# A change to a kernel

A Trainium2 kernel in raw Bass. Each change is traced through the code before it is run; then its result is given, and at the end why.

## The inputs

From the reference program:

~~~python
kernel_name = 'mk_cond_resid_d4_seqx_r4_8ca259'
~~~

The reference program's inputs, by name, type and shape:

~~~text
x: float32 [64, 64, 512]
itok_B_0_3: int32 [64]
itok_B_0_6: int32 [64]
itok_B_0_7: int32 [64]
itok_B_1_198: int32 [64]
L0_cond_W_base: float32 [512, 512]
L0_cond_Wt: float32 [512, 512]
L0_cond_A: float32 [4, 16, 512]
L0_cond_B_w: float32 [4, 512, 16]
L0_cond_Wp: float32 [512, 512]
L0_cond_scaling: float32 [4]
L1_cond_W: float32 [512, 512]
L1_cond_A: float32 [8, 16, 512]
L1_cond_Bm: float32 [8, 512, 16]
L1_cond_scalings: float32 [8]
L2_cond_weights: float32 [8, 64, 64]
L3_cond_weights: float32 [200, 64, 64]
~~~

## The kernel

This version passes the check below.

~~~python
from contextlib import ExitStack
import concourse.bass as bass
from concourse import mybir
ALU = mybir.AluOpType
ACT = mybir.ActivationFunctionType
F32 = mybir.dt.float32
F32R = mybir.dt.float32r
I32 = mybir.dt.int32
PART = 128
BATCH = 64
SEQ = 64
D = 512
RANK = 16
E0 = 4
E1 = 8
E2 = 8
E3 = 200
KC = D // PART
PAIRS = BATCH * SEQ // PART
QUAD = 4
QUADS = PAIRS // QUAD
R0 = E0 * RANK
R1 = E1 * RANK
EF = E0 * E1
ZR = 4 * RANK
def wait(eng, sem, value):
    if not isinstance(value, int) or value > 0:
        eng.wait_ge(sem, value)
def build(nc, x, e0_ids, e1_ids, e2_ids, e3_ids, w_base, w_t, a0, b0, w_p, s0, w1, a1, b1, s1, w2, w3, out):
    ctx = ExitStack()
    with ctx:
        def sb(name, shape, dt=F32, of=ctx):
            return of.enter_context(nc.sbuf_tensor(name, shape, dt))
        def sem(name):
            return ctx.enter_context(nc.semaphore(name))
        v_table = nc.dram_tensor("v_table", [R0 + R1, D], F32, kind="Internal").ap()
        ident = sb("ident", [PART, PART])
        ident2 = sb("ident2", [PART, SEQ])
        fold = sb("fold", [PART, R0], F32R)
        owner = sb("owner", [PART, E1])
        owner0 = sb("owner0", [PART, E0])
        ids = sb("ids", [PART, 4, BATCH], I32)
        code_part = sb("code_part", [1, 3, BATCH], I32)
        ef_code = sb("ef_code", [1, PAIRS], I32)
        g_code = sb("g_code", [1, QUADS], I32)
        lane = sb("lane", [PART, PAIRS], I32)
        lane64 = sb("lane64", [PART, PAIRS], I32)
        w3_rows = sb("w3_rows", [PART, PAIRS], I32)
        is_e2 = sb("is_e2", [PART, 2])
        is_e = sb("is_e", [PART, 1])
        row_shift = sb("row_shift", [PART, 1])
        ef_ids = sb("ef_ids", [PART, 3, BATCH])
        v_rows = sb("v_rows", [PART, 2, QUADS], I32)
        first = ExitStack()
        w1_sb = sb("w1_sb", [PART, KC, D], of=first)
        wp_sb = sb("wp_sb", [PART, KC, D], of=first)
        first.close()
        g01 = sb("g01", [PART, 2, KC, D], F32R)
        second = ExitStack()
        wb_sb = sb("wb_sb", [PART, KC, D], of=second)
        wt_sb = sb("wt_sb", [PART, KC, D], of=second)
        second.close()
        u_sel = [sb(f"u_sel{n}", [PART, KC, 2, ZR // 2]) for n in range(2)]
        v_sel = sb("v_sel", [PART, 2, D])
        o_sb = sb("o_sb", [PART, QUAD, D])
        y_all = [sb(f"y_all{n}", [PART, KC, PART]) for n in range(2)]
        third = ExitStack()
        wpT = sb("wpT", [PART, 2, KC, D], F32R, of=third)
        third.close()
        yy = [sb(f"yy{u}", [PART, KC, 2, PART], F32R) for u in range(QUAD)]
        wt = sb("wt", [PART, 2, KC, D], F32R)
        wb = sb("wb", [PART, 2, KC, D], F32R)
        g1 = sb("g1", [PART, 2, KC, D], F32R)
        a0_sb = sb("a0_sb", [R0, D])
        a1_sb = sb("a1_sb", [PART, D])
        b0_sb = sb("b0_sb", [PART, E0, KC, RANK])
        b1_sb = sb("b1_sb", [PART, E1, KC, RANK])
        s0_sb = sb("s0_sb", [PART, E0])
        s1_sb = sb("s1_sb", [PART, E1])
        w2_sb = sb("w2_sb", [PART, E2 // 2, SEQ])
        b0_by = sb("b0_by", [PART, 2, KC, E0, RANK], F32R)
        b0_now = sb("b0_now", [PART, KC, E0, RANK])
        b1_by = sb("b1_by", [PART, KC, E1, RANK])
        a0T = sb("a0T", [PART, 2, KC, R0], F32R)
        a1T = sb("a1T", [PART, 2, KC, R1], F32R)
        v0 = sb("v0", [R0, D])
        v0T = sb("v0T", [PART, 2, KC, 2, R0], F32R)
        u0T = sb("u0T", [PART, D], F32R)
        gu1T = sb("gu1T", [PART, D])
        gu1 = sb("gu1", [PART, KC, E1, RANK])
        v1 = sb("v1", [PART, D])
        cross_all = sb("cross_all", [PART, E1, E0, RANK])
        cross = sb("cross", [PART, 2, EF * RANK], F32R)
        v0g1 = sb("v0g1", [R0, D])
        u_tab = sb("u_tab", [PART, KC, E0 + EF, RANK])
        w2T = sb("w2T", [PART, E2, SEQ])
        w3_all = sb("w3_all", [PART, PAIRS, SEQ])
        p_now = sb("p_now", [PART, QUAD, SEQ])
        w2_sel = sb("w2_sel", [PART, QUAD, SEQ])
        w3_now = sb("w3_now", [PART, QUAD, SEQ])
        x_raw = sb("x_raw", [PART, QUAD, D])
        z = sb("z", [PART, 2, SEQ])
        y_ps = ctx.enter_context(nc.psum_tensor("y_ps", [PART, 2, D], F32))
        o_ps = [ctx.enter_context(nc.psum_tensor(f"o_ps{n}", [PART, D], F32)) for n in range(QUAD)]
        z_ps = ctx.enter_context(nc.psum_tensor("z_ps", [PART, D], F32))
        p_ps = ctx.enter_context(nc.psum_tensor("p_ps", [PART, D], F32))
        bank = [y_ps[:, 0, :], p_ps[:, :], y_ps[:, 1, :], o_ps[2][:, :],
                o_ps[0][:, :], o_ps[1][:, :], z_ps[:, :], o_ps[3][:, :]]
        ones_set = sem("ones_set")
        ident_set = sem("ident_set")
        ident2_set = sem("ident2_set")
        ids_in, e3_in = sem("ids_in"), sem("e3_in")
        a1_in = sem("a1_in")
        w1_in = [sem(f"w1_in{k}") for k in range(KC)]
        wb_in = [sem(f"wb_in{k}") for k in range(KC)]
        a0_in, wt_in = sem("a0_in"), sem("wt_in")
        wp_in = [sem(f"wp_in{h}") for h in range(2)]
        wt_split = sem("wt_split")
        b0_in, b1_in, w2_in = sem("b0_in"), sem("b1_in"), sem("w2_in")
        w3_in = [sem(f"w3_in{n}") for n in range(3)]
        w1_plus, wb_plus = sem("w1_plus"), sem("wb_plus")
        b_scaled = sem("b_scaled")
        w3_plus = sem("w3_plus")
        setup_ps = sem("setup_ps")
        setup_act = sem("setup_act")
        setup_dve = sem("setup_dve")
        table_out = sem("table_out")
        iota_set, code_step, code_set, rows_set = sem("iota_set"), sem("code_step"), sem("code_set"), sem("rows_set")
        v_rows_set = sem("v_rows_set")
        w2_placed = sem("w2_placed")
        p_done, p_set = sem("p_done"), sem("p_set")
        x_in = [sem(f"x_in{h}") for h in range(2)]
        y_done, yh_set, yl_set = sem("y_done"), sem("yh_set"), sem("yl_set")
        yf_set = sem("yf_set")
        u_placed = sem("u_placed")
        z_done, z_set = sem("z_done"), sem("z_set")
        v_in = sem("v_in")
        v_done = sem("v_done")
        o_done, o_set, o_set_dve = sem("o_done"), sem("o_set"), sem("o_set_dve")
        o_out = [sem(f"o_out{h}") for h in range(2)]
        x_rows = x.rearrange("(n b) s d -> n (b s) d", b=2).rearrange("n p d -> p n d")
        out_rows = out.rearrange("(n b) s d -> n (b s) d", b=2).rearrange("n p d -> p n d")
        w3_flat = w3.rearrange("e c d -> (e c) d")
        ORDER = {"g1_0": 0, "g1_1": 1, "g1_2": 2, "g1_3": 3, "wpT_0": 0, "wpT_1": 1, "wpT_2": 2, "wpT_3": 3,
                 "a1T": 0, "w2T": 1, "a0T": 2, "v0": 3, "v0T": 0, "v1": 1, "gu1T": 2, "cross": 3,
                 "v0g1": 0, "u0T": 1, "gu1": 0, "u0": 3, "up_0": 0, "up_1": 3, "up_2": 2, "up_3": 1,
                 "g01_0": 6, "g01_1": 4, "g01_2": 5, "g01_3": 7}
        ACT_STEPS = ["g1_0", "wb_high_0", "g1_1", "wb_high_1", "g1_2", "g1_3", "b0_high", "wb_high_2", "wb_high_3",
                     "wpT_0", "wpT_1", "wpT_2", "wpT_3", "a1T", "a0T", "wt_high", "v0", "v0T", "v1",
                     "gu1T", "cross_high", "v0g1", "u0T", "gu1", "u0",
                     "g01_0", "g01_1", "g01_2", "g01_3"]
        DVE_STEPS = ["g1_0", "wb_low_0", "g1_1", "wb_low_1", "g1_2", "g1_3", "b0_low", "wb_low_2", "wb_low_3",
                     "wpT_0", "wpT_1", "wpT_2", "wpT_3", "a1T", "w2T_0", "w2T", "a0T",
                     "v0T", "cross", "cross_low", "u0T",
                     "up_0", "up_1", "up_2", "up_3",
                     "g01_0", "g01_1", "g01_2", "g01_3"]
        ACT_DONE = {name: n + 1 for n, name in enumerate(ACT_STEPS)}
        DVE_DONE = {name: n + 1 for n, name in enumerate(DVE_STEPS)}
        place = {name: n for n, name in enumerate(ORDER)}
        def y_of(u):
            return y_ps[:, :, D // 2 * (u % 2):D // 2 * (u % 2) + D // 2].rearrange("p b (k t) -> p b k t", k=KC)
        def z_rows(u, b):
            at = SEQ // 2 * (2 * (u % 2) + (b + u // 2) % 2)
            return slice(at, at + SEQ // 2)
        def next_half(i, h):
            return i + (h + 1) // 2, (h + 1) % 2
        def bank_of(name):
            return bank[ORDER[name]]
        block = ctx.enter_context(nc.Block())
        @block.sync
        def _(sp):
            w1_rows = w1.rearrange("(c p) d -> p c d", p=PART)
            wb_rows = w_base.rearrange("(c p) d -> p c d", p=PART)
            wp_rows = w_p.rearrange("(c p) d -> p c d", p=PART)
            def load_wb(k):
                sp.dma_start(wb_sb[:, k, :], wb_rows[:, k, :]).then_inc(wb_in[k], 16)
            for c in range(KC):
                sp.dma_start(w1_sb[:, c, :], w1_rows[:, c, :]).then_inc(w1_in[c], 16)
            for k in range(2):
                load_wb(k)
            for h in range(2):
                sp.dma_start(wp_sb[:, 2 * h:2 * h + 2, :], wp_rows[:, 2 * h:2 * h + 2, :]).then_inc(wp_in[h], 16)
            sp.dma_start(b0_sb[:, :, :, :], b0.rearrange("e (p s) r -> p e s r", s=KC)).then_inc(b0_in, 16)
            for k in range(2, KC):
                load_wb(k)
            sp.dma_start(ids[:, 3, :], e3_ids.partition_broadcast(PART)).then_inc(e3_in, 16)
            sp.dma_start(a1_sb[:, :], a1.rearrange("f r d -> (f r) d")).then_inc(a1_in, 16)
            sp.dma_start(wt_sb[:, :, :], w_t.rearrange("(c p) d -> p c d", p=PART)).then_inc(wt_in, 16)
            sp.dma_start(w2_sb[:, :, :], w2.rearrange("(n g) c d -> (g c) n d", g=2)).then_inc(w2_in, 16)
            sp.dma_start(a0_sb[:, :], a0.rearrange("e r d -> (e r) d")).then_inc(a0_in, 16)
            sp.dma_start(b1_sb[:, :, :, :], b1.rearrange("e (p s) r -> p e s r", s=KC)).then_inc(b1_in, 16)
            def load(i, h):
                wait(sp, y_done, QUAD * (i - 1) + 2 * h + 2)
                sp.dma_start(x_raw[:, 2 * h:2 * h + 2, :],
                             x_rows[:, bass.ds(QUAD * i + 2 * h, 2), :]).then_inc(x_in[h], 16)
            def store_last(u):
                sp.wait_ge(o_set if u % 2 == 0 else o_set_dve, 2 * (QUADS - 1) + u // 2 + 1)
                sp.dma_start(out_rows[:, PAIRS - QUAD + u, :], o_sb[:, u, :]).then_inc(o_out[u // 2], 16)
            def store(i, h):
                sp.wait_ge(o_set, 2 * i + h + 1)
                sp.wait_ge(o_set_dve, 2 * i + h + 1)
                sp.dma_start(out_rows[:, bass.ds(QUAD * i + 2 * h, 2), :],
                             o_sb[:, 2 * h:2 * h + 2, :]).then_inc(o_out[h], 16)
            for h in range(2):
                load(0, h)
            sp.wait_ge(setup_act, ACT_DONE["v1"])
            sp.dma_start(v_table[R0:, :], v1[:, :]).then_inc(table_out, 16)
            sp.wait_ge(setup_act, ACT_DONE["v0g1"])
            sp.dma_start(v_table[0:R0, :], v0g1[:, :]).then_inc(table_out, 16)
            load(1, 0)
            load(1, 1)
            load(2, 0)
            def turn(i, loads=2):
                for h in range(2):
                    store(i - 1, h)
                    if loads > h:
                        load(i + 1 + h, 1 - h)
            with sp.Fori(1, QUADS - 2) as i:
                turn(i)
            turn(QUADS - 2, 1)
            turn(QUADS - 1, 0)
            for u in range(QUAD):
                store_last(u)
            for h in range(2):
                sp.wait_ge(o_out[h], 16 * (QUADS - 1) + 32)
        @block.gpsimd
        def _(pool):
            nc.gpsimd.memset(ident[:, :], 0.0).then_inc(ones_set, 1)
            nc.gpsimd.iota(lane[:, :], pattern=[[0, PAIRS]], base=0, channel_multiplier=1).then_inc(iota_set, 1)
            nc.gpsimd.memset(owner[:, :], 1.0).then_inc(ones_set, 1)
            pool.wait_ge(ones_set, 2)
            nc.gpsimd.affine_select(out=ident[:, :], in_=ident[:, :], compare_op=ALU.not_equal, fill=1.0,
                                    base=0, pattern=[[-1, PART]], channel_multiplier=1).then_inc(ident_set, 1)
            nc.gpsimd.affine_select(out=owner[:, :], in_=owner[:, :], compare_op=ALU.is_ge, fill=0.0,
                                    base=0, pattern=[[-RANK, E1]], channel_multiplier=1).then_inc(ones_set, 1)
            pool.wait_ge(ones_set, 3)
            nc.gpsimd.affine_select(out=owner[:, :], in_=owner[:, :], compare_op=ALU.is_ge, fill=0.0,
                                    base=RANK - 1, pattern=[[RANK, E1]], channel_multiplier=-1).then_inc(ident_set, 1)
            def gather_w3(pairs):
                for j in pairs:
                    pool.indirect_dma_start(
                        out=w3_all[:, j, :], out_offset=None, in_=w3_flat,
                        in_offset=bass.IndirectOffsetOnAxis(ap=w3_rows[:, j:j + 1], axis=0)
                    ).then_inc(w3_in[min(j // QUAD, 2)], 16)
            def fetch_v(i):
                wait(pool, v_done, 2 * QUAD * i)
                for h in range(2):
                    pool.indirect_dma_start(
                        out=v_sel[:, h, :], out_offset=None, in_=v_table,
                        in_offset=bass.IndirectOffsetOnAxis(ap=v_rows[:, h, i:i + 1], axis=0)
                    ).then_inc(v_in, 16)
            def place_u(i, u):
                code = pool.value_load(ef_code[0:1, bass.ds(QUAD * i + u, 1)], min_val=0, max_val=(E0 * E1) ** 2 - 1)
                for b in range(2):
                    for part, e in ((0, (code >> (5 * b)) & (E0 - 1)), (1, ((code >> (5 * b)) & (EF - 1)) + E0)):
                        nc.gpsimd.tensor_copy(
                            u_sel[u % 2][:, :, b, RANK * part:RANK * part + RANK],
                            u_tab[:, :, bass.ds(e, 1), :].rearrange("p k a r -> p k (a r)")
                        ).then_inc(u_placed, 1)
            def plus_wb(k):
                pool.wait_ge(wb_in[k], 16)
                blk = wb_sb[:, k, PART * k:PART * k + PART]
                nc.gpsimd.tensor_tensor(blk, blk, ident[:, :], ALU.add).then_inc(wb_plus, 1)
            for c in range(KC):
                pool.wait_ge(w1_in[c], 16)
                blk = w1_sb[:, c, PART * c:PART * c + PART]
                nc.gpsimd.tensor_tensor(blk, blk, ident[:, :], ALU.add).then_inc(w1_plus, 1)
            for k in range(2):
                plus_wb(k)
            for k in range(2, KC):
                plus_wb(k)
            pool.wait_ge(rows_set, 1)
            gather_w3(range(0, QUAD))
            pool.wait_ge(setup_act, ACT_DONE["wt_high"])
            nc.gpsimd.tensor_tensor(wt[:, 1, :, :], wt_sb[:, :, :], wt[:, 0, :, :].bitcast(F32),
                                    ALU.subtract).then_inc(wt_split, 1)
            gather_w3(range(QUAD, 2 * QUAD))
            pool.wait_ge(wt_split, 1)
            pool.wait_ge(setup_dve, DVE_DONE["wb_low_3"])
            pool.wait_ge(code_set, 1)
            pool.wait_ge(setup_act, ACT_DONE["u0"])
            pool.wait_ge(setup_dve, DVE_DONE["up_3"])
            for u in range(2):
                place_u(0, u)
            pool.wait_ge(table_out, 32)
            pool.wait_ge(v_rows_set, 4)
            fetch_v(0)
            for i in range(QUADS):
                for h in range(2):
                    to, part = next_half(i, h)
                    if to < QUADS:
                        if h == 0 and i > 0:
                            fetch_v(i)
                        pool.wait_ge(z_done, 2 * i + h + 1)
                        for u in range(2 * part, 2 * part + 2):
                            place_u(to, u)
                    if h == 0 and i < QUADS - 2:
                        pool.wait_ge(w3_plus, i + 2)
                        gather_w3(range(QUAD * (i + 2), QUAD * (i + 3)))
        @block.scalar
        def _(act):
            def read(name, dst, src):
                act.wait_ge(setup_ps, place[name] + 1)
                nc.scalar.activation(dst, src, ACT.Copy).then_inc(setup_act, 1)
            def high(dst, src):
                nc.scalar.activation(dst, src, ACT.Copy).then_inc(setup_act, 1)
            sc = nc.scalar
            sc.dma_start(s0_sb[:, :], s0.partition_broadcast(PART)).then_inc(b0_in, 16)
            sc.dma_start(s1_sb[:, :], s1.partition_broadcast(PART)).then_inc(b1_in, 16)
            for n, t in enumerate((e0_ids, e1_ids, e2_ids)):
                rows = PART if n < 2 else 1
                sc.dma_start(ids[0:rows, n, :], t.partition_broadcast(rows)).then_inc(ids_in, 16)
            def high_wb(k):
                act.wait_ge(wb_plus, k + 1)
                high(wb[:, 0, k, :], wb_sb[:, k, :])
            def read_g1(k):
                read(f"g1_{k}", g1[:, 0, k, :], bank_of(f"g1_{k}"))
            for k in range(2):
                read_g1(k)
                high_wb(k)
            for k in range(2, KC):
                read_g1(k)
            act.wait_ge(b_scaled, 1)
            high(b0_by[:, 0, :, :, :], b0_now[:, :, :, :])
            for k in range(2, KC):
                high_wb(k)
            for s in range(KC):
                read(f"wpT_{s}", wpT[:, 0, s, :], bank_of(f"wpT_{s}"))
            read("a1T", a1T[:, 0, :, :].rearrange("p k r -> p (k r)"), bank_of("a1T"))
            read("a0T", a0T[:, 0, :, :].rearrange("p k r -> p (k r)"), bank_of("a0T")[:, 0:KC * R0])
            act.wait_ge(wt_in, 16)
            high(wt[:, 0, :, :], wt_sb[:, :, :])
            read("v0", v0[:, :], bank_of("v0")[0:R0, :])
            read("v0T", v0T[:, 0, :, :, :], bank_of("v0T")[:, 0:KC * R0].rearrange("p (k r) -> p k r", k=KC)
                 .unsqueeze(2).to_broadcast([PART, KC, 2, R0]))
            read("v1", v1[:, :].rearrange("p (n s) -> p s n", s=KC),
                 bank_of("v1").rearrange("p (s n) -> p s n", s=KC))
            read("gu1T", gu1T[:, :], bank_of("gu1T"))
            act.wait_ge(setup_dve, DVE_DONE["cross"])
            high(cross[:, 0, :], cross_all[:, :, :, :].rearrange("p f e r -> p (f e r)"))
            read("v0g1", v0g1[:, :], bank_of("v0g1")[0:R0, :])
            read("u0T", u0T[0:R0, :], bank_of("u0T")[0:R0, :])
            read("gu1", gu1[:, :, :, :].rearrange("p k f r -> p (k f r)"), bank_of("gu1"))
            def high_y(i, u):
                act.wait_ge(yf_set, QUAD * i + u + 1)
                wait(act, o_done, QUAD * (i - 1) + u + 1)
                nc.scalar.activation(yy[u][:, :, 0, :], y_all[u % 2][:, :, :], ACT.Copy).then_inc(yh_set, 1)
            def copy_p(i):
                act.wait_ge(p_done, 2 * QUAD * (i + 1))
                wait(act, y_done, QUAD * i)
                nc.scalar.activation(p_now[:, :, :], p_ps[:, 0:QUAD * SEQ].rearrange("p (n d) -> p n d", d=SEQ),
                                     ACT.Copy).then_inc(p_set, 1)
            def copy_z(i, h):
                act.wait_ge(z_done, 2 * i + h + 1)
                wait(act, v_done, 2 * QUAD * i)
                nc.scalar.activation(z[:, h, :], z_ps[:, 0:SEQ], ACT.Copy).then_inc(z_set, 1)
            def copy_out(i, u, done=2 * QUAD):
                act.wait_ge(v_done, 2 * QUAD * i + done)
                wait(act, o_out[u // 2], 16 * i)
                nc.scalar.activation(o_sb[:, u, :], o_ps[u][:, :], ACT.Copy).then_inc(o_set, 1)
            def turn(i, first=False):
                if not first:
                    for u in (0, 2):
                        copy_out(i - 1, u)
                copy_z(i, 0)
                if not first:
                    copy_p(i + 1)
                for u in range(2, QUAD):
                    high_y(i, u)
                copy_z(i, 1)
                if first:
                    copy_p(1)
                for u in range(2):
                    high_y(i + 1, u)
            read("u0", u_tab[:, :, 0:E0, :].rearrange("p k e r -> p k (e r)"),
                 bank_of("u0")[:, 0:KC * R0].rearrange("p (k r) -> p k r", k=KC))
            copy_p(0)
            for t in range(KC):
                read(f"g01_{t}", g01[:, 0, t, :], bank_of(f"g01_{t}"))
            for u in range(2):
                high_y(0, u)
            turn(0, first=True)
            with act.Fori(1, QUADS - 1) as i:
                turn(i)
            for u in (0, 2):
                copy_out(QUADS - 2, u)
            copy_z(QUADS - 1, 0)
            for u in range(2, QUAD):
                high_y(QUADS - 1, u)
            copy_z(QUADS - 1, 1)
            for u in (0, 2):
                copy_out(QUADS - 1, u, QUAD if u < 2 else 2 * QUAD)
        @block.vector
        def _(dve):
            def link(ins):
                steps[0] += 1
                ins.then_inc(code_step, 1)
                dve.wait_ge(code_step, steps[0])
            steps = [0]
            def find_w3_rows():
                dve.wait_ge(e3_in, 16)
                dve.wait_ge(iota_set, 1)
                for b in range(2):
                    half = slice(SEQ * b, SEQ * b + SEQ)
                    link(nc.vector.tensor_scalar(lane64[half, :], lane[half, :], float(-SEQ * b), None, ALU.add))
                    last = nc.vector.scalar_tensor_tensor(
                        out=w3_rows[half, :], in0=ids[half, 3, :].rearrange("p (j b) -> p b j", b=2)[:, b],
                        scalar=float(SEQ), in1=lane64[half, :], op0=ALU.mult, op1=ALU.add)
                    if b == 0:
                        link(last)
                last.then_inc(rows_set, 1)
            def find_row_shift():
                dve.wait_ge(iota_set, 1)
                even = owner[:, :].rearrange("p (j two) -> p two j", two=2)[:, 0]
                link(nc.vector.tensor_tensor(is_e2[:, :], even[:, 0:2], even[:, 2:4], ALU.add))
                link(nc.vector.tensor_tensor(is_e[:, :], is_e2[:, 0:1], is_e2[:, 1:2], ALU.add))
                for g in range(4):
                    rows = slice(2 * RANK * g, 2 * RANK * g + 2 * RANK)
                    link(nc.vector.scalar_tensor_tensor(
                        out=row_shift[rows, :], in0=is_e[rows, :], scalar=float(RANK - R0), in1=lane[rows, 0:1],
                        op0=ALU.mult, op1=ALU.add))
                    link(nc.vector.tensor_scalar(row_shift[rows, :], row_shift[rows, :],
                                                 float(R0 - RANK - 2 * RANK * g), None, ALU.add))
            def find_v_rows():
                link(nc.vector.tensor_tensor(ef_ids[:, 0, :], ids[:, 0, :], ids[:, 1, :], ALU.subtract))
                link(nc.vector.tensor_tensor(ef_ids[:, 1, :], ef_ids[:, 0, :],
                                             is_e[:, :].to_broadcast([PART, BATCH]), ALU.mult))
                link(nc.vector.tensor_tensor(ef_ids[:, 2, :], ef_ids[:, 1, :], ids[:, 1, :], ALU.add))
                for g in range(4):
                    rows = slice(2 * RANK * g, 2 * RANK * g + 2 * RANK)
                    step = 5 - 2 * (g % 2)
                    pick = ef_ids[rows, 2, :].rearrange("p (i c) -> p c i", i=QUADS)[:, g:g + step + 1:step]
                    nc.vector.scalar_tensor_tensor(
                        out=v_rows[rows, :, :], in0=pick, scalar=float(RANK),
                        in1=row_shift[rows, :].unsqueeze(2).to_broadcast([2 * RANK, 2, QUADS]),
                        op0=ALU.mult, op1=ALU.add).then_inc(v_rows_set, 1)
            def scale(n, b_in, b_sb, b_by, s_sb):
                dve.wait_ge(b_in, 32)
                nc.vector.tensor_tensor(b_by[:, :, :, :].rearrange("p s e r -> p e s r"), b_sb[:, :, :, :],
                                        s_sb[:, :].unsqueeze(2).unsqueeze(3).to_broadcast([PART, n, KC, RANK]),
                                        ALU.mult).then_inc(b_scaled, 1)
            def read(name, dst, src, in1, op):
                dve.wait_ge(setup_ps, place[name] + 1)
                nc.vector.tensor_tensor(dst, src, in1, op).then_inc(setup_dve, 1)
            def low(dst, src, high, ready):
                dve.wait_ge(setup_act, ACT_DONE[ready])
                nc.vector.tensor_tensor(dst, src, high.bitcast(F32), ALU.subtract).then_inc(setup_dve, 1)
            def read_low(name, dst, src, high):
                dve.wait_ge(setup_act, ACT_DONE[name])
                read(name, dst, src, high.bitcast(F32), ALU.subtract)
            def low_wb(k):
                low(wb[:, 1, k, :], wb_sb[:, k, :], wb[:, 0, k, :], f"wb_high_{k}")
            def low_g1(k):
                read_low(f"g1_{k}", g1[:, 1, k, :], bank_of(f"g1_{k}"), g1[:, 0, k, :])
            dve.wait_ge(ident_set, 2)
            for b in range(2):
                half = slice(SEQ * b, SEQ * b + SEQ)
                nc.vector.tensor_copy(ident2[half, :], ident[half, half]).then_inc(ident2_set, 1)
                nc.vector.tensor_copy(fold[half, :], ident[half, half]).then_inc(ident2_set, 1)
            nc.vector.tensor_tensor(owner0[:, :], owner[:, 0:E0], owner[:, E0:], ALU.add).then_inc(ident2_set, 1)
            find_row_shift()
            for k in range(2):
                low_g1(k)
                low_wb(k)
            for k in range(2, KC):
                low_g1(k)
            scale(E0, b0_in, b0_sb, b0_now, s0_sb)
            low(b0_by[:, 1, :, :, :], b0_now[:, :, :, :], b0_by[:, 0, :, :, :], "b0_high")
            for k in range(2, KC):
                low_wb(k)
            find_w3_rows()
            for s in range(KC):
                read_low(f"wpT_{s}", wpT[:, 1, s, :], bank_of(f"wpT_{s}"), wpT[:, 0, s, :])
            read_low("a1T", a1T[:, 1, :, :].rearrange("p k r -> p (k r)"), bank_of("a1T"),
                     a1T[:, 0, :, :].rearrange("p k r -> p (k r)"))
            scale(E1, b1_in, b1_sb, b1_by, s1_sb)
            w2_bank = bank_of("w2T")[0:SEQ, :].rearrange("p (g c) -> p g c", c=SEQ)
            eye = ident[0:SEQ, 0:SEQ].unsqueeze(1).to_broadcast([SEQ, E2, SEQ])
            for b in range(2):
                read("w2T", w2T[SEQ * b:SEQ * b + SEQ, :, :], w2_bank, eye, ALU.add)
            read_low("a0T", a0T[:, 1, :, :].rearrange("p k r -> p (k r)"), bank_of("a0T")[:, 0:KC * R0],
                     a0T[:, 0, :, :].rearrange("p k r -> p (k r)"))
            read_low("v0T", v0T[:, 1, :, :, :], bank_of("v0T")[:, 0:KC * R0].rearrange("p (k r) -> p k r", k=KC)
                     .unsqueeze(2).to_broadcast([PART, KC, 2, R0]), v0T[:, 0, :, :, :])
            dve.wait_ge(ids_in, 48)
            link(nc.vector.scalar_tensor_tensor(out=code_part[:, 0, :], in0=ids[0:1, 1, :], scalar=float(E0),
                                                in1=ids[0:1, 0, :], op0=ALU.mult, op1=ALU.add))
            ef = code_part[:, 0, :].rearrange("p (j b) -> p b j", b=2)
            link(nc.vector.scalar_tensor_tensor(out=ef_code[:, :], in0=ef[:, 1], scalar=float(E0 * E1),
                                                in1=ef[:, 0], op0=ALU.mult, op1=ALU.add))
            src, step_of = ids[0:1, 2, :], float(E2)
            for to in (code_part[:, 1, 0:BATCH // 2], code_part[:, 2, 0:BATCH // 4], g_code[:, :]):
                two = src.rearrange("p (j b) -> p b j", b=2)
                last = nc.vector.scalar_tensor_tensor(out=to, in0=two[:, 1], scalar=step_of, in1=two[:, 0],
                                                      op0=ALU.mult, op1=ALU.add)
                src, step_of = to, step_of * step_of
                if to.shape[1] > QUADS:
                    link(last)
            last.then_inc(code_set, 1)
            dve.wait_ge(ident2_set, 5)
            read("cross", cross_all[:, :, :, :],
                 bank_of("cross")[:, 0:R1].rearrange("p (f r) -> p f r", r=RANK)
                 .unsqueeze(2).to_broadcast([PART, E1, E0, RANK]),
                 owner0[:, :].unsqueeze(1).unsqueeze(3).to_broadcast([PART, E1, E0, RANK]), ALU.mult)
            low(cross[:, 1, :], cross_all[:, :, :, :].rearrange("p f e r -> p (f e r)"), cross[:, 0, :], "cross_high")
            def copy_y(i, u):
                dve.wait_ge(y_done, QUAD * i + u // 2 * 2 + 2)
                wait(dve, z_done, 2 * i + u // 2)
                wait(dve, yl_set, QUAD * i + u - 1)
                nc.vector.tensor_copy(y_all[u % 2][:, :, :].rearrange("p k (b t) -> p b k t", b=2),
                                      y_of(u)).then_inc(yf_set, 1)
            def low_y(i, u):
                dve.wait_ge(yh_set, QUAD * i + u + 1)
                wait(dve, o_done, QUAD * (i - 1) + u + 1)
                nc.vector.tensor_tensor(yy[u][:, :, 1, :], y_all[u % 2][:, :, :],
                                        yy[u][:, :, 0, :].bitcast(F32), ALU.subtract).then_inc(yl_set, 1)
            def add_w3(i):
                if isinstance(i, int) and i < 2:
                    dve.wait_ge(w3_in[i], 16 * QUAD)
                else:
                    dve.wait_ge(w3_in[2], 16 * QUAD * (i - 1))
                wait(dve, p_done, 2 * QUAD * i)
                nc.vector.tensor_tensor(w3_now[:, :, :], w3_all[:, bass.ds(QUAD * i, QUAD), :], ident2[:, :].unsqueeze(1).to_broadcast([PART, QUAD, SEQ]),
                                        ALU.add).then_inc(w3_plus, 1)
            def load_g(i):
                return dve.value_load(g_code[0:1, bass.ds(i, 1)], min_val=0, max_val=E2 ** (2 * QUAD) - 1)
            def place_w2(i):
                wait(dve, p_done, 2 * QUAD * i)
                code = load_g(i)
                for u in range(QUAD):
                    for b in range(2):
                        g = (code >> (3 * (2 * u + b))) & (E2 - 1)
                        rows = slice(SEQ * b, SEQ * b + SEQ)
                        nc.vector.tensor_copy(w2_sel[rows, u, :],
                                              w2T[rows, bass.ds(g, 1), :].rearrange("p a c -> p (a c)")
                                              ).then_inc(w2_placed, 1)
            def copy_out(i, u, done=2 * QUAD):
                dve.wait_ge(v_done, 2 * QUAD * i + done)
                wait(dve, o_out[u // 2], 16 * i)
                nc.vector.tensor_copy(o_sb[:, u, :], o_ps[u][:, :]).then_inc(o_set_dve, 1)
            def pass_y(i, h):
                for u in range(2 * h, 2 * h + 2):
                    copy_y(i, u)
                for u in range(2 * h, 2 * h + 2):
                    low_y(i, u)
            def turn(i, first=False, ahead=True, more=True):
                if not first:
                    for u in (1, 3):
                        copy_out(i - 1, u)
                pass_y(i, 1)
                if ahead:
                    place_w2(i + 2)
                if more:
                    pass_y(i + 1, 0)
                if ahead:
                    add_w3(i + 2)
            add_w3(0)
            dve.wait_ge(setup_dve, DVE_DONE["w2T"])
            dve.wait_ge(code_set, 1)
            place_w2(0)
            read_low("u0T", u0T[R0:, :], bank_of("u0T")[0:R0, :], u0T[0:R0, :])
            dve.wait_ge(setup_act, ACT_DONE["gu1"])
            for k in range(KC):
                read(f"up_{k}", u_tab[:, k, E0:, :].rearrange("p (f e) r -> p f e r", f=E1),
                     bank_of(f"up_{k}").rearrange("p (f e r) -> p f e r", f=E1, e=E0),
                     gu1[:, k, :, :].unsqueeze(2).to_broadcast([PART, E1, E0, RANK]), ALU.add)
            find_v_rows()
            for t in range(KC):
                read_low(f"g01_{t}", g01[:, 1, t, :], bank_of(f"g01_{t}"), g01[:, 0, t, :])
            pass_y(0, 0)
            add_w3(1)
            place_w2(1)
            turn(0, first=True)
            with dve.Fori(1, QUADS - 2) as i:
                turn(i)
            turn(QUADS - 2, ahead=False)
            turn(QUADS - 1, ahead=False, more=False)
            for u in (1, 3):
                copy_out(QUADS - 1, u, 2 * (u + 1))
        @block.tensor
        def _(pe):
            def free_bank(name):
                last = None
                for before in list(ORDER)[:place[name]]:
                    if ORDER[before] == ORDER[name]:
                        last = before
                if last in ACT_DONE:
                    pe.wait_ge(setup_act, ACT_DONE[last])
                if last in DVE_DONE:
                    pe.wait_ge(setup_dve, DVE_DONE[last])
            def mm(dst, lhsT, rhs, start, stop):
                return nc.tensor.matmul(dst, lhsT, rhs, start=start, stop=stop)
            def product(dst, lhsT, rhs, chunks=KC):
                for k in range(chunks):
                    for a, b in ((0, 0), (0, 1), (1, 0)):
                        last = mm(dst, lhsT(a, k), rhs(b, k), k == 0 and a == b == 0, k == chunks - 1 and a == 1)
                return last
            def flip(name, src, chunks, rows=PART):
                for k in range(chunks):
                    last = nc.tensor.transpose(bank_of(name)[:, rows * k:rows * k + rows],
                                               src[:, PART * k:PART * k + PART], ident[0:rows, 0:rows])
                last.then_inc(setup_ps, 1)
            def g01_step(k):
                pe.wait_ge(setup_dve, max(DVE_DONE[f"g1_{k}"], DVE_DONE[f"wb_low_{k}"]))
                for t in range(KC):
                    for a, b in ((0, 0), (0, 1), (1, 0)):
                        last = mm(bank_of(f"g01_{t}"), wb[:, a, k, PART * t:PART * t + PART], g1[:, b, k, :],
                                  k == 0 and a == b == 0, k == KC - 1 and a == 1)
                    if k == KC - 1:
                        last.then_inc(setup_ps, 1)
            def keep_warm(count):
                for _ in range(count):
                    nc.tensor.transpose(o_ps[3][:, 0:PART], ident[:, :], ident[:, :])
            pe.wait_ge(ident_set, 1)
            keep_warm(16)
            for c in range(KC):
                pe.wait_ge(w1_plus, c + 1)
                for k in range(KC):
                    last = nc.tensor.transpose(bank_of(f"g1_{k}")[:, PART * c:PART * c + PART],
                                               w1_sb[:, c, PART * k:PART * k + PART], ident[:, :])
                    if c == KC - 1:
                        last.then_inc(setup_ps, 1)
            g01_step(0)
            g01_step(1)
            for s in range(KC):
                free_bank(f"wpT_{s}")
                for h in range(2):
                    pe.wait_ge(wp_in[h], 16)
                    for o in range(2 * h, 2 * h + 2):
                        last = nc.tensor.transpose(bank_of(f"wpT_{s}")[:, PART * o:PART * o + PART],
                                                   wp_sb[:, o, s::KC], ident[:, :])
                last.then_inc(setup_ps, 1)
            pe.wait_ge(a1_in, 16)
            free_bank("a1T")
            flip("a1T", a1_sb, KC)
            pe.wait_ge(w2_in, 16)
            free_bank("w2T")
            for n in range(E2 // 2):
                last = nc.tensor.transpose(bank_of("w2T")[0:SEQ, PART * n:PART * n + PART],
                                           w2_sb[:, n, :], ident[:, :])
            last.then_inc(setup_ps, 1)
            pe.wait_ge(a0_in, 16)
            free_bank("a0T")
            flip("a0T", a0_sb, KC, R0)
            free_bank("v0")
            pe.wait_ge(setup_dve, DVE_DONE["b0_low"])
            for s in range(KC):
                pe.wait_ge(setup_dve, DVE_DONE[f"wpT_{s}"])
                for a, b in ((0, 0), (0, 1), (1, 0)):
                    last = mm(bank_of("v0")[0:R0, :], b0_by[:, a, s, :, :].rearrange("p e r -> p (e r)"),
                              wpT[:, b, s, :], s == 0 and a == b == 0, s == KC - 1 and a == 1)
            last.then_inc(setup_ps, 1)
            free_bank("v0T")
            pe.wait_ge(setup_act, ACT_DONE["v0"])
            flip("v0T", v0, KC, R0)
            free_bank("v1")
            pe.wait_ge(b_scaled, 2)
            for s in range(KC):
                last = nc.tensor.transpose(bank_of("v1")[:, PART * s:PART * s + PART],
                                           b1_by[:, s, :, :].rearrange("p e r -> p (e r)"), ident[:, :])
            last.then_inc(setup_ps, 1)
            free_bank("gu1T")
            pe.wait_ge(setup_dve, DVE_DONE["a1T"])
            product(bank_of("gu1T"), lambda a, k: a1T[:, a, k, :], lambda b, k: wb[:, b, k, :]).then_inc(setup_ps, 1)
            free_bank("cross")
            pe.wait_ge(setup_dve, DVE_DONE["v0T"])
            product(bank_of("cross")[:, 0:R1], lambda a, k: v0T[:, a, k, :, :].rearrange("p t r -> p (t r)"),
                    lambda b, k: a1T[:, b, k, :]).then_inc(setup_ps, 1)
            free_bank("v0g1")
            pe.wait_ge(setup_dve, DVE_DONE["g1_3"])
            product(bank_of("v0g1")[0:R0, :], lambda a, k: v0T[:, a, k, 0, :],
                    lambda b, k: g1[:, b, k, :]).then_inc(setup_ps, 1)
            free_bank("u0T")
            pe.wait_ge(setup_dve, DVE_DONE["a0T"])
            pe.wait_ge(wt_split, 1)
            product(bank_of("u0T")[0:R0, :], lambda a, k: a0T[:, a, k, :],
                    lambda b, k: wt[:, b, k, :]).then_inc(setup_ps, 1)
            def token_ready(i):
                pe.wait_ge(w2_placed, 2 * QUAD * (i + 1))
                pe.wait_ge(w3_plus, i + 1)
                wait(pe, p_set, i)
            def token_mix(i):
                for u in range(QUAD):
                    for b in range(2):
                        rows = slice(SEQ * b, SEQ * b + SEQ)
                        mm(p_ps[rows, SEQ * u:SEQ * u + SEQ], w2_sel[rows, u, :], w3_now[rows, u, :],
                           True, True).then_inc(p_done, 1)
            def mix_ready(i, h):
                pe.wait_ge(x_in[h], 16 * (i + 1))
                pe.wait_ge(p_set, i + 1)
            def mix(h):
                for u in range(2 * h, 2 * h + 2):
                    for k in range(KC):
                        for half in range(2):
                            to = slice(SEQ * half, SEQ * half + SEQ)
                            col = D // 2 * (u % 2) + SEQ * k
                            d = PART * k + SEQ * half
                            for b in range(2):
                                rows = slice(SEQ * b, SEQ * b + SEQ)
                                last = mm(y_ps[to, b, col:col + SEQ], x_raw[rows, u, d:d + SEQ], p_now[rows, u, :],
                                          True, True)
                    last.then_inc(y_done, 1)
            def apply(i, u, ready=None):
                wait(pe, o_set if u % 2 == 0 else o_set_dve, 2 * (i - 1) + u // 2 + 1)
                pe.wait_ge(yl_set, QUAD * i + u + 1)
                for k in range(KC):
                    mm(o_ps[u][:, :], yy[u][:, k, 0, :], g01[:, 0, k, :], k == 0, False)
                    mm(o_ps[u][:, :], yy[u][:, k, 0, :], g01[:, 1, k, :], False, False)
                    if k == KC - 1 and ready is not None:
                        ready()
                    last = mm(o_ps[u][:, :], yy[u][:, k, 1, :], g01[:, 0, k, :], False, False)
                last.then_inc(o_done, 1)
            def close_ready(i, h):
                pe.wait_ge(z_set, 2 * i + h + 1)
                pe.wait_ge(v_in, 16 * 2 * (i + 1))
            def close(us):
                for u in us:
                    for b in range(2):
                        rows, to = z_rows(u, b), slice(SEQ * b, SEQ * b + SEQ)
                        mm(o_ps[u][to, :], z[rows, u // 2, :], v_sel[rows, u // 2, :], False, True).then_inc(v_done, 1)
            def reduce_ready(i, h):
                pe.wait_ge(yf_set, QUAD * i + 2 * h + 2)
                pe.wait_ge(u_placed, 4 * (QUAD * i + 2 * h + 2))
                wait(pe, z_set, 2 * i + h)
            def reduce(h):
                for k in range(KC):
                    for u in range(2 * h, 2 * h + 2):
                        for b in range(2):
                            done = mm(z_ps[z_rows(u, b), 0:SEQ], u_sel[u % 2][:, k, b, :],
                                      y_all[u % 2][:, k, SEQ * b:SEQ * b + SEQ], k == 0, k == KC - 1)
                done.then_inc(z_done, 1)
            def turn(i, first=False, last=False):
                reduce_ready(i, 0)
                if not first and not last:
                    token_ready(i + 1)
                reduce(0)
                if not first and not last:
                    token_mix(i + 1)
                apply(i, 0, lambda: mix_ready(i, 1))
                mix(1)
                apply(i, 1, (lambda: close_ready(i, 0)) if last else None)
                if last:
                    close(range(0, 2))
                reduce_ready(i, 1)
                if first:
                    token_ready(1)
                reduce(1)
                if first:
                    token_mix(1)
                apply(i, 2, None if last else lambda: mix_ready(i + 1, 0))
                if not last:
                    mix(0)
                apply(i, 3, lambda: close_ready(i, 1))
                close(range(2 if last else 0, QUAD))
            free_bank("gu1")
            pe.wait_ge(setup_act, ACT_DONE["gu1T"])
            flip("gu1", gu1T, KC)
            free_bank("u0")
            pe.wait_ge(setup_dve, DVE_DONE["u0T"])
            pe.wait_ge(ident2_set, 5)
            for k in range(KC):
                last = mm(bank_of("u0")[:, R0 * k:R0 * k + R0], u0T[:, PART * k:PART * k + PART], fold[:, :], True, True)
            last.then_inc(setup_ps, 1)
            pe.wait_ge(setup_dve, DVE_DONE["cross_low"])
            for k in range(KC):
                free_bank(f"up_{k}")
                for b in range(2):
                    last = mm(bank_of(f"up_{k}"), u0T[:, PART * k:PART * k + PART], cross[:, b, :], b == 0, b == 1)
                last.then_inc(setup_ps, 1)
            g01_step(2)
            pe.wait_ge(setup_dve, DVE_DONE["up_3"])
            token_ready(0)
            token_mix(0)
            g01_step(3)
            mix_ready(0, 0)
            mix(0)
            pe.wait_ge(setup_dve, DVE_DONE["g01_3"])
            turn(0, first=True)
            with pe.Fori(1, QUADS - 1) as i:
                turn(i)
            turn(QUADS - 1, last=True)
_INS = ['x', 'itok_B_0_3', 'itok_B_0_6', 'itok_B_0_7', 'itok_B_1_198',
        'L0_cond_W_base', 'L0_cond_Wt', 'L0_cond_A', 'L0_cond_B_w', 'L0_cond_Wp', 'L0_cond_scaling',
        'L1_cond_W', 'L1_cond_A', 'L1_cond_Bm', 'L1_cond_scalings', 'L2_cond_weights', 'L3_cond_weights']
def kernel(**inputs):
    import numpy as _np
    import concourse.bacc as _bacc
    from concourse import mybir as _mybir
    from concourse.bass_utils import run_bass_kernel_spmd as _run
    nc = _bacc.Bacc("TRN2", target_bir_lowering=False, num_devices=1)
    arrays, args = {}, []
    for name in _INS:
        a = _np.ascontiguousarray(inputs[name])
        arrays[f"in_{name}_dram"] = a
        args.append(nc.dram_tensor(f"in_{name}_dram", a.shape, _mybir.dt.from_np(a.dtype), kind="ExternalInput").ap())
    args.append(nc.dram_tensor("out_dram", (BATCH, SEQ, D), F32, kind="ExternalOutput").ap())
    build(nc, *args)
    r = _run(nc, [arrays], core_ids=[0])
    return r.results[0]["out_dram"]
~~~

## The check

Each version is built for the chip and then run in the instruction-level simulator with its race detector on. The run must end, and the outputs must be finite and agree with the reference within bounds. A version can fail by a data race, a semaphore race, a deadlock, NaN or inf, wrong values, a read of memory that it has not written, or a refusal by the build. The simulator fills memory that was never written with NaN and refuses most reads of bytes that still belong to an earlier tile.

## Change 1, to the kernel above

~~~diff
--- before.py
+++ after.py
@@ -141,10 +141,10 @@
         x_rows = x.rearrange("(n b) s d -> n (b s) d", b=2).rearrange("n p d -> p n d")
         out_rows = out.rearrange("(n b) s d -> n (b s) d", b=2).rearrange("n p d -> p n d")
         w3_flat = w3.rearrange("e c d -> (e c) d")
-        ORDER = {"g1_0": 0, "g1_1": 1, "g1_2": 2, "g1_3": 3, "wpT_0": 0, "wpT_1": 1, "wpT_2": 2, "wpT_3": 3,
-                 "a1T": 0, "w2T": 1, "a0T": 2, "v0": 3, "v0T": 0, "v1": 1, "gu1T": 2, "cross": 3,
-                 "v0g1": 0, "u0T": 1, "gu1": 0, "u0": 3, "up_0": 0, "up_1": 3, "up_2": 2, "up_3": 1,
-                 "g01_0": 6, "g01_1": 4, "g01_2": 5, "g01_3": 7}
+        ORDER = {"g1_0": 0, "g1_1": 1, "g1_2": 2, "g1_3": 6, "wpT_0": 0, "wpT_1": 1, "wpT_2": 2, "wpT_3": 6,
+                 "a1T": 0, "w2T": 1, "a0T": 2, "v0": 6, "v0T": 0, "v1": 1, "gu1T": 2, "cross": 6,
+                 "v0g1": 0, "u0T": 1, "gu1": 0, "u0": 6, "up_0": 1, "up_1": 6, "up_2": 2, "up_3": 0,
+                 "g01_0": 4, "g01_1": 5, "g01_2": 3, "g01_3": 7}
         ACT_STEPS = ["g1_0", "wb_high_0", "g1_1", "wb_high_1", "g1_2", "g1_3", "b0_high", "wb_high_2", "wb_high_3",
                      "wpT_0", "wpT_1", "wpT_2", "wpT_3", "a1T", "a0T", "wt_high", "v0", "v0T", "v1",
                      "gu1T", "cross_high", "v0g1", "u0T", "gu1", "u0",
@@ -363,22 +363,20 @@
                     for u in (0, 2):
                         copy_out(i - 1, u)
                 copy_z(i, 0)
-                if not first:
-                    copy_p(i + 1)
+                copy_p(i + 1)
                 for u in range(2, QUAD):
                     high_y(i, u)
                 copy_z(i, 1)
-                if first:
-                    copy_p(1)
                 for u in range(2):
                     high_y(i + 1, u)
             read("u0", u_tab[:, :, 0:E0, :].rearrange("p k e r -> p k (e r)"),
                  bank_of("u0")[:, 0:KC * R0].rearrange("p (k r) -> p k r", k=KC))
             copy_p(0)
+            high_y(0, 0)
             for t in range(KC):
                 read(f"g01_{t}", g01[:, 0, t, :], bank_of(f"g01_{t}"))
-            for u in range(2):
-                high_y(0, u)
+                if t == 0:
+                    high_y(0, 1)
             turn(0, first=True)
             with act.Fori(1, QUADS - 1) as i:
                 turn(i)
@@ -497,6 +495,7 @@
                 if to.shape[1] > QUADS:
                     link(last)
             last.then_inc(code_set, 1)
+            find_v_rows()
             dve.wait_ge(ident2_set, 5)
             read("cross", cross_all[:, :, :, :],
                  bank_of("cross")[:, 0:R1].rearrange("p (f r) -> p f r", r=RANK)
@@ -564,12 +563,17 @@
                 read(f"up_{k}", u_tab[:, k, E0:, :].rearrange("p (f e) r -> p f e r", f=E1),
                      bank_of(f"up_{k}").rearrange("p (f e r) -> p f e r", f=E1, e=E0),
                      gu1[:, k, :, :].unsqueeze(2).to_broadcast([PART, E1, E0, RANK]), ALU.add)
-            find_v_rows()
-            for t in range(KC):
+            def low_g01(t):
                 read_low(f"g01_{t}", g01[:, 1, t, :], bank_of(f"g01_{t}"), g01[:, 0, t, :])
-            pass_y(0, 0)
+            place_w2(1)
             add_w3(1)
-            place_w2(1)
+            for u in range(2):
+                copy_y(0, u)
+            low_y(0, 0)
+            low_g01(0)
+            low_y(0, 1)
+            for t in range(1, KC):
+                low_g01(t)
             turn(0, first=True)
             with dve.Fori(1, QUADS - 2) as i:
                 turn(i)
@@ -700,10 +704,12 @@
                                 last = mm(y_ps[to, b, col:col + SEQ], x_raw[rows, u, d:d + SEQ], p_now[rows, u, :],
                                           True, True)
                     last.then_inc(y_done, 1)
-            def apply(i, u, ready=None):
+            def apply(i, u, ready=None, first=False):
                 wait(pe, o_set if u % 2 == 0 else o_set_dve, 2 * (i - 1) + u // 2 + 1)
                 pe.wait_ge(yl_set, QUAD * i + u + 1)
                 for k in range(KC):
+                    if first:
+                        pe.wait_ge(setup_dve, DVE_DONE[f"g01_{k}"])
                     mm(o_ps[u][:, :], yy[u][:, k, 0, :], g01[:, 0, k, :], k == 0, False)
                     mm(o_ps[u][:, :], yy[u][:, k, 0, :], g01[:, 1, k, :], False, False)
                     if k == KC - 1 and ready is not None:
@@ -731,25 +737,24 @@
                 done.then_inc(z_done, 1)
             def turn(i, first=False, last=False):
                 reduce_ready(i, 0)
-                if not first and not last:
+                mix_ready(i, 1)
+                if not last:
                     token_ready(i + 1)
                 reduce(0)
-                if not first and not last:
+                mix(1)
+                if not last:
                     token_mix(i + 1)
-                apply(i, 0, lambda: mix_ready(i, 1))
-                mix(1)
+                apply(i, 0, first=first)
                 apply(i, 1, (lambda: close_ready(i, 0)) if last else None)
                 if last:
                     close(range(0, 2))
                 reduce_ready(i, 1)
-                if first:
-                    token_ready(1)
+                if not last:
+                    mix_ready(i + 1, 0)
                 reduce(1)
-                if first:
-                    token_mix(1)
-                apply(i, 2, None if last else lambda: mix_ready(i + 1, 0))
                 if not last:
                     mix(0)
+                apply(i, 2)
                 apply(i, 3, lambda: close_ready(i, 1))
                 close(range(2 if last else 0, QUAD))
             free_bank("gu1")
@@ -767,14 +772,14 @@
                 for b in range(2):
                     last = mm(bank_of(f"up_{k}"), u0T[:, PART * k:PART * k + PART], cross[:, b, :], b == 0, b == 1)
                 last.then_inc(setup_ps, 1)
+            pe.wait_ge(setup_dve, DVE_DONE["up_0"])
+            token_ready(0)
+            token_mix(0)
             g01_step(2)
             pe.wait_ge(setup_dve, DVE_DONE["up_3"])
-            token_ready(0)
-            token_mix(0)
-            g01_step(3)
             mix_ready(0, 0)
             mix(0)
-            pe.wait_ge(setup_dve, DVE_DONE["g01_3"])
+            g01_step(3)
             turn(0, first=True)
             with pe.Fori(1, QUADS - 1) as i:
                 turn(i)
~~~

### Trace

1. The hunks, in order.
- `ORDER`: bank 6 (`z_ps`) replaces bank 3 for `g1_3`, `wpT_3`, `v0`, `cross`, `u0`. `up_0..3` go to banks 1, 6, 2, 0 and `g01_0..3` to 4, 5, 3, 7.
- Scalar: `copy_p(i + 1)` always comes before `high_y(i, 2)`. `high_y(0, 0)` and `high_y(0, 1)` surround `g01_0`.
- Vector: `find_v_rows()` follows `code_set`. `place_w2(1)`, `add_w3(1)` and the first y pass now precede or interleave with `low_g01`.
- Tensor `apply`: per-k wait on `setup_dve` in the first turn.
- Tensor `turn`: `mix(1)` and `token_mix(i+1)` follow `reduce(0)`, and `mix(0)` follows `reduce(1)`; the waits are hoisted.
- Tensor prologue: `token_mix(0)` waits for `up_0` only, `g01_step(3)` goes after `mix(0)`, and the `g01_3` wait is gone.

2. Does a setup product overwrite a live bank? Bank list: 0 `y_ps0`, 1 `p_ps`, 2 `y_ps1`, 3 `o_ps2`, 4 `o_ps0`, 5 `o_ps1`, 6 `z_ps`, 7 `o_ps3`.
- Bank 6 sequence: `g1_3`, `wpT_3`, `v0`, `cross`, `u0`, `up_1`. `free_bank` picks the immediate predecessor: `wpT_3` waits both engines for `g1_3`, `v0` both for `wpT_3`, `cross` waits ACT `v0`, `u0` waits DVE `cross`, `up_1` waits ACT `u0`.
- `up_0` in bank 1 waits ACT and DVE `u0T`; `up_2` waits ACT `gu1T`; `up_3` waits ACT `gu1`.
- The `g01` banks 4, 5, 3, 7 have no other setup user except `keep_warm` in 7, which is earlier on the same engine, and `g01_3` opens with start true. All close. The key order of `ORDER` is unchanged, so `place` and the `setup_ps` counts still match the tensor program.

3. Tensor prologue. `token_mix(0)` writes bank 1. Its last reader is the `up_0` add on Vector, and `pe.wait_ge(setup_dve, DVE_DONE["up_0"])` covers it. `token_ready(0)` needs `w2_placed` 8 and `w3_plus` 1, both issued before Vector's `u0T` step. `mix(0)` writes banks 0 and 2, last read by `up_3` and `up_2`; the `up_3` wait covers both. `reduce(0)` writes bank 6, whose `up_1` read precedes `up_3`.

4. Does the removed `g01_3` wait expose anything? In turn 0, before `apply`, the tensor engine writes banks 6, 0, 2 and 1, none of them a `g01` bank. `apply(0, 0, first=True)` writes bank 4 at k=0 after `DVE_DONE["g01_0"]`; that Vector read itself waited for the Scalar read through `read_low`. At k=1..3 it waits for `g01_1..3` before using `g01[:, :, k, :]`. After k=3 banks 5, 3 and 7 are read out, so `apply(0, 1)`, `(0, 2)`, `(0, 3)` are covered.

5. Is there a start-up cycle?
- Scalar: `u0`, `copy_p(0)` at `p_done` 8 gives `p_set` 1, then `high_y(0,0)` at `yf_set` 1, `g01_0`, `high_y(0,1)`, `g01_1..3`.
- Vector: `up_3`, `place_w2(1)` and `add_w3(1)` at `p_done` 8, both copies at `y_done` 2, `low_y(0,0)` at `yh_set` 1, `low_g01(0)`, `low_y(0,1)` at `yh_set` 2, then the rest.
- Tensor: `token_mix(0)`, `mix(0)` with `p_set` 1, `g01_step(3)` with no dependence on the y pass.
- `add_w3(1)` needs `w3_in[1]` 64, gathered by Pool long before. Everything is satisfiable, and `ACT_STEPS` and `DVE_STEPS` orders are kept because the y operations count elsewhere.

6. Turn 0 on the tensor engine. `reduce_ready(0,0)` needs `yf_set` 2, `u_placed` 8. `mix_ready(0,1)` needs `x_in[1]` 16. `token_ready(1)` needs `w2_placed` 16, `w3_plus` 2, `p_set` 1; Vector issued the first two before the copies. Does `mix(1)` overwrite y that Vector still reads, since u=2 shares columns with u=0? `yf_set` 2 says both copies finished. `token_mix(1)` overwrites `p_ps` after `p_set` 1. `p_done` reaches 16 and `y_done` 4.

7. Does the earlier `copy_p(1)` destroy `p_now` under `mix(1)`? It waits `y_done` 4, the end of `mix(1)`. Tensor then passes `apply(0,0)` and `(0,1)` at `yl_set` 1, 2. `reduce_ready(0,1)` needs `yf_set` 4 (`copy_y(0,3)` needs `y_done` 4, `z_done` 1, `yl_set` 2) and `z_set` 1. `mix_ready(1,0)` needs `p_set` 2 and `x_in[0]` 32. `copy_z(0,0)` then `copy_p(1)` on Scalar supply them; `load(1,0)` needs only `y_done` 2. `mix(0)` for quad 1 writes y after `yf_set` 4.

8. Middle trip i=3. Entry needs `yf_set` 14, `z_set` 6, `u_placed` 56, `x_in[1]` 64, `w2_placed` 40, `w3_plus` 5. Vector's turn 2 ends with `pass_y(3,0)` (`y_done` 14 from `mix(0)` in tensor turn 2, `z_done` 6) and `add_w3(4)` (`p_done` 32, from tensor turn 2). `load(3,1)` is in sync turn 2 after `store(1,0)` and at `y_done` 12, all earlier. The gather for group 4 waits `w3_plus` 4. No back edge.

9. Last trip. `QUADS` is 8. Tensor turn 6 mixes tokens for 7; Vector made them in turn 5; Scalar turn 6 does `copy_p(7)`. Turn 7 runs `mix(1)` at `p_set` 8, `x_in[1]` 128 and skips the i+1 work. `close_ready(7,0)` remains on `apply(7,1)`. Counts balance.

10. Is `find_v_rows` early enough for its inputs? It reads `ids` after `ids_in` 48, `is_e` and `row_shift` from linked operations, and `link` keeps counting `steps[0]` in program order. `v_rows_set` still reaches 4, and `fetch_v(0)` waits for it.

11. Shared SBUF from the closed stacks. `y_all0` overlays the tail of `wt_sb`: `copy_y(0,0)` follows `y_done` 2, and the tensor engine waited `wt_split` before `u0T`. `yy` overlays `wpT`, last read by the `v0` matmuls, earlier than `mix(0)`. `v_sel` and `u_sel` overlay `wb_sb`; Pool still waits for `wb_low_3`. `g01` overlays `w1_sb` and `wp_sb`, whose transposes precede `setup_ps` for `g01_0`.

12. Accumulation bits: the Trainium skill's PSUM page says a first matmul clears bits over its bank and the quadrants it writes. The open `g01` groups keep banks 4, 5, 3, 7 to themselves while `up`, token and y products use 0, 1, 2, 6; `z_ps` groups occupy separate 32-row quadrants. Nothing open is cleared.

13. No fault is found. The riskiest new access is `apply(0, 0)` writing `o_ps0` over the `g01_0` sum without the old global wait; `pe.wait_ge(setup_dve, DVE_DONE[f"g01_{k}"])` at k=0 closes it. The forecast is a pass.

Verdict before the run: it passes the check (chance of passing: 90 in 100).

### Result

The version passed the check. It also gave the right result on a Trainium2 chip.

## Why change 1 passed

A near version failed with a data race:

~~~text
PsumBankConflict: PSUM bank conflict (core 0): PE WRITE(z_ps) and the earlier Activation READ(z_ps) both use PSUM bank 6, partitions 0-31, and nothing orders them: the earlier instruction is Activation instruction #33 and engine PE is only synchronized with Activation instructions through #31.
Prior Instruction I-2068 : ACT Activation wait:S[setup_ps]>=25 out=[dt.float32r@g01_set:[[4096, 128], [1, 512]]] in=[dt.float32@z_ps_set:[[512, 128], [1, 512]], 0, 1, 0] func=ActivationFunctionType.Copy  update:S[setup_act]++1
[cut]
~~~

From that version to this one:

~~~diff
--- before.py
+++ after.py
@@ -142,8 +142,8 @@
         out_rows = out.rearrange("(n b) s d -> n (b s) d", b=2).rearrange("n p d -> p n d")
         w3_flat = w3.rearrange("e c d -> (e c) d")
-        ORDER = {"g1_0": 0, "g1_1": 1, "g1_2": 2, "g1_3": 3, "wpT_0": 0, "wpT_1": 1, "wpT_2": 2, "wpT_3": 3,
-                 "a1T": 0, "w2T": 1, "a0T": 2, "v0": 3, "v0T": 0, "v1": 1, "gu1T": 2, "cross": 3,
-                 "v0g1": 0, "u0T": 1, "gu1": 0, "u0": 3, "up_0": 1, "up_1": 3, "up_2": 2, "up_3": 0,
-                 "g01_0": 6, "g01_1": 4, "g01_2": 5, "g01_3": 7}
+        ORDER = {"g1_0": 0, "g1_1": 1, "g1_2": 2, "g1_3": 6, "wpT_0": 0, "wpT_1": 1, "wpT_2": 2, "wpT_3": 6,
+                 "a1T": 0, "w2T": 1, "a0T": 2, "v0": 6, "v0T": 0, "v1": 1, "gu1T": 2, "cross": 6,
+                 "v0g1": 0, "u0T": 1, "gu1": 0, "u0": 6, "up_0": 1, "up_1": 6, "up_2": 2, "up_3": 0,
+                 "g01_0": 4, "g01_1": 5, "g01_2": 3, "g01_3": 7}
         ACT_STEPS = ["g1_0", "wb_high_0", "g1_1", "wb_high_1", "g1_2", "g1_3", "b0_high", "wb_high_2", "wb_high_3",
                      "wpT_0", "wpT_1", "wpT_2", "wpT_3", "a1T", "a0T", "wt_high", "v0", "v0T", "v1",
~~~

The weakest place is turn 0 on the tensor engine. The old `pe.wait_ge(setup_dve, DVE_DONE["g01_3"])` is gone, so `reduce(0)` can write `z_ps` before the `g01` sums are read out.

In the near version `"g01_0": 6` put a sum in `z_ps`. The message names the pair: a PE write of `z_ps` against the Activation read with `setup_ps` >= 25. `place["g01_0"] + 1` is 25, so that read is `read("g01_0", ...)`. PE was ordered only through Activation #31, likely `copy_p(0)`, which `p_set` covers.

Here `ORDER` puts `g01_0..3` in banks 4, 5, 3, 7. Before the first `apply`, turn 0 writes only banks 6, 0, 2 and 1. Bank 6 now ends its setup use with `up_1`, which is covered by the wait on `up_3`. Bank 4 is written by `apply(0, 0)` only after `DVE_DONE["g01_0"]`, and that Vector read itself waited for the Scalar read. The k = 1..3 waits cover banks 5, 3 and 7 before `apply` 1, 2 and 3.

The rule comes from the message and the PSUM page: two engines on one bank and quadrant must be ordered. In the kernel before the change, `g01_0` also sat in bank 6, and the wait on `g01_3` protected it.

The near `ORDER` would likely also expose `g01_1` in bank 4 to `apply(0, 0)` (not run).

The trace in hindsight. Steps 2 to 4 decided it: the bank list, bank 6 closed by the `up_3` wait, and the per-k waits.

Step 7 is false in "`load(1,0)` needs only `y_done` 2". That is the wait inside `load`, but the sync queue first passes waits on `setup_act` for `v1` and `v0g1`. Both come before `u0` on Scalar, so no cycle follows.

The other counts recompute: 14, 6, 56, 64, 40, 5 and 32 for trip 3, and 8 and 128 for the last. Step 13 names `o_ps0` as the riskiest access; the near run failed on `z_ps`, which steps 3 and 4 had closed.

Step 11 rests on the allocator reusing closed stacks in order, which is not printed. The pass settles the start-up cycle and race doubts for the simulator; the chip run gave the right result.

To carry over. When a global wait before a loop is replaced by per-step waits inside it, list every PSUM bank the loop writes before the first such wait, and check that no setup sum still awaiting its readers sits there.
